# A change to a kernel

A Trainium2 kernel in raw Bass for eight cores. Each change is traced through the code before it is run; then its result is given, and at the end why.

## The inputs

The reference program's inputs, by name, type and shape, before any split over the cores:

~~~text
x: float32 [8, 256, 256]
ctx_1024: float32 [8, 77, 256]
g_xattn: float32 [2]
g_ffn: float32 [2]
L0_xattn_Wq: float32 [256, 256]
L0_xattn_Wk: float32 [256, 256]
L0_xattn_Wv: float32 [256, 256]
L0_xattn_Wo: float32 [256, 256]
L0_ffn_w1: float32 [1024, 256]
L0_ffn_b1: float32 [1024]
L0_ffn_w2: float32 [256, 1024]
L0_ffn_b2: float32 [256]
L1_xattn_W_q: float32 [256, 256]
L1_xattn_W_kv: float32 [256, 512]
L1_xattn_W_proj: float32 [256, 256]
L1_ffn_router_w: float32 [8, 256]
L1_ffn_router_b: float32 [8]
L1_ffn_expert_w: float32 [8, 256, 256]
L1_ffn_expert_b: float32 [8, 256]
~~~

## The kernel

This version passes the check below. Parts that the changes do not touch are left out, as marked.

~~~python
from contextlib import ExitStack
import concourse.bass as bass
from concourse import mybir
import numpy as np
F32 = mybir.dt.float32
F16 = mybir.dt.float16
BF16 = mybir.dt.bfloat16
ALU = mybir.AluOpType
ACT = mybir.ActivationFunctionType
AX = mybir.AxisListType
CORES = 8
P = 128
S, D = 256, 256
T, C = S // P, D // P
KEYS = 77
H, HD = 16, 16
F = 1024
FC = F // P
E = 8
HALF = 512
STRIPES = 4
STRIPE = P // STRIPES
# ... lines 23 to 25 left out
HK = H * KEYS
PC = -(-HK // P)
VH = 3
VW = HD + 1
FIRST_HEAD = [min(P * c // KEYS, H - VH) for c in range(PC)]
# ... lines 31 to 36 stand in the diff
XCLIP = EPS * EPS
HCLIP = EPS * EPS ** 0.5
IDENT, KMASK, VMASK, RANK = 0, P, P + 2 * 8, P + 2 * 8 + PC * VH
CTX = RANK + E
WK0 = CTX + C * KEYS
PACK_A = WK0 + C * D
class Attention:
    def __init__(self, sb, sem, layer, t, banks, x_in, before=None):
        n = f"a{layer}t{t}_"
        self.layer, self.t, self.banks, self.x_in = layer, t, banks, x_in
        self.score_bank = (2, 3, 0, 1) if t == 0 else (0, 1, 2, 3)
# ... lines 48 to 51 left out
        self.centred = sb(n + "centred", [P, D])
        self.xT = sb(n + "xT", [P, C, P])
# ... lines 54 to 60 stand in the diff
        self.x_out = sb(n + "x_out", [P, D])
        n = f"a{t}_"
        self.s_stats = before.s_stats if before else sem(n + "stats_steps")
        self.s_rstd = before.s_rstd if before else sem(n + "rstd_ready")
        self.s_xT_psum = before.s_xT_psum if before else sem(n + "xT_psum")
        self.s_xT = before.s_xT if before else sem(n + "xT_ready")
        self.s_q_psum = before.s_q_psum if before else sem(n + "q_psum")
        self.s_qT = before.s_qT if before else sem(n + "qT_ready")
        self.s_scores = before.s_scores if before else sem(n + "scores_psum")
        self.s_max = before.s_max if before else sem(n + "max_ready")
# ... lines 71 to 78 stand in the diff
        self.s_headsT = before.s_headsT if before else sem(n + "headsT_ready")
        self.s_out_psum = before.s_out_psum if before else sem(n + "out_psum")
        self.s_x_out = before.s_x_out if before else sem(n + "x_out_ready")
    def nth(self, n, steps=1):
        return self.layer * steps + n
    def bank(self, g):
        return self.banks[self.score_bank[g]]
class FeedForward:
    def __init__(self, sb, sem, t, banks):
        n = f"f{t}_"
        self.t, self.banks = t, banks
# ... lines 90 to 93 left out
        self.centred = sb(n + "centred", [P, D])
        self.absmax = sb(n + "absmax", [P, 1])
# ... lines 96 to 101 stand in the diff
        self.sumsq = sb(n + "sumsq", [P, 2])
        self.hmax = sb(n + "hmax", [P, 2])
# ... lines 104 to 115 left out
        self.s_xm = sem(n + "xm_ready")
# ... lines 117 to 123 stand in the diff
        self.s_undo = sem(n + "undo_steps")
# ... lines 125 to 134 left out
        self.t, self.banks, self.spare = t, banks, spare
# ... lines 136 to 140 left out
        self.xT = sb(n + "xT", [P, C, P])
# ... lines 142 to 159 left out
        self.s_router = sem(n + "router_psum")
# ... lines 161 to 170 left out
def flamingo_kernel(nc, x, pack_a, wq0, wv0, wo0, w1, w2, layer1, experts, g_xattn, g_ffn, b1, b2,
                    router_w, router_b, expert_b, out):
    ctx = ExitStack()
    with ctx:
        def sb(n, shape, dt=F32):
            return ctx.enter_context(nc.sbuf_tensor(n, shape, dt))
        def sem(n):
            return ctx.enter_context(nc.semaphore(n))
        psum = [ctx.enter_context(nc.psum_tensor(f"bank{t}", [P, STRIPES, HALF], F32)) for t in range(T)]
        banks = [[psum[t][:, i, :] for i in range(STRIPES)] for t in range(T)]
        x_in = [sb(f"x_in{t}", [P, D]) for t in range(T)]
        first = sb("first", [P, PACK_A])
        ident = first[:, IDENT:IDENT + P]
        key_mask = [first[:, KMASK + 8 * n:KMASK + 8 * (n + 1)] for n in range(2)]
        value_mask = first[:, VMASK:VMASK + PC * VH]
# ... lines 186 to 194 left out
        wo = [wo0_sb, layer1_sb[:, 3, :, :]]
# ... lines 196 to 202 stand in the diff
        eb_sb = sb("eb_sb", [E, D])
        ones = sb("ones", [P, P])
        warm = sb("warm", [P, 64], BF16)
        pick = sb("pick", [KEYS, 3 * KEYS], F16)
        v_parts = sb("v_parts", [KEYS, 2, D], F16)
        minus_half = sb("minus_half", [P, 1])
        minus_magic = sb("minus_magic", [P, 1])
        seen = sb("seen", [P, 1])
# ... lines 211 to 217 stand in the diff
        w12_t = sb("w12_t", [P, 2, FC * D], BF16)
        w1t = w12_t[:, 0, :].rearrange("p (c f) -> p c f", c=C)
        w2t = w12_t[:, 1, :].rearrange("p (f d) -> p f d", f=FC)
        ew_high = sb("ew_high", [P, C, E, D], F16)
        ew_low = sb("ew_low", [P, C, E, D], F16)
        A0 = [Attention(sb, sem, 0, t, banks[t], x_in[t]) for t in range(T)]
        all_scores = [psum[t][:, :, 0:C * SK].rearrange("p g (o n) -> p g o n", o=C) for t in range(T)]
        FF = [FeedForward(sb, sem, t, banks[t]) for t in range(T)]
        A1 = [Attention(sb, sem, 1, t, banks[t], FF[t].x_out, A0[t]) for t in range(T)]
        EX = [Experts(sb, sem, t, banks[t], banks[0][2 + t]) for t in range(T)]
        s_x = [sem(f"x_loaded{t}") for t in range(T)]
        (s_first, s_wq0, s_wv0, s_wo0, s_w1, s_w2, s_layer1, s_ew0, s_ew1, s_gates_in, s_small) = (
# ... lines 230 to 236 stand in the diff
        s_k = [sem(f"k_blocks_ready{n}") for n in range(2)]
        s_v_psum = [sem(f"v_rows_psum{n}") for n in range(2)]
        s_v = [sem(f"v_blocks_ready{n}") for n in range(2)]
        s_v_ones = sem("v_ones_ready")
# ... lines 241 to 243 left out
        s_v_high = [sem(f"v_high{n}") for n in range(2)]
        s_v_low = [sem(f"v_low{n}") for n in range(2)]
        s_abs = [sem(f"abs_summed{n + 1}") for n in range(2)]
        s_abs_psum = [sem(f"abs_psum{n + 1}") for n in range(2)]
        s_mean = [sem(f"weight_mean_steps{n + 1}") for n in range(2)]
# ... lines 249 to 251 left out
        s_v1_copy = sem("values1_copied")
# ... lines 253 to 256 left out
        PIECES = abs_sum.shape[2]
# ... lines 258 to 262 left out
        def _(sp):
            sp.dma_start(x_in[0][:, :], x[0:P, :]).then_inc(s_x[0], 16)
            sp.dma_start(first[:, :], pack_a).then_inc(s_first, 16)
            sp.dma_start(x_in[1][:, :], x[P:S, :]).then_inc(s_x[1], 16)
            sp.dma_start(wq0_sb[:, :, :].rearrange("p c n -> p (c n)"), wq0).then_inc(s_wq0, 16)
            sp.dma_start(wv0_sb[:, :, :].rearrange("p c n -> p (c n)"), wv0).then_inc(s_wv0, 16)
            sp.dma_start(w12[:, 0, :], w1).then_inc(s_w1, 16)
            sp.dma_start(gates[:, 0:2], g_xattn.partition_broadcast(P)).then_inc(s_gates_in, 16)
            sp.dma_start(gates[:, 2:4], g_ffn.partition_broadcast(P)).then_inc(s_gates_in, 16)
# ... lines 272 to 278 stand in the diff
            sp.dma_start(eb_sb[:, :], expert_b).then_inc(s_small, 16)
            for c, done in enumerate((s_ew0, s_ew1)):
                sp.dma_start(ew[:, c, :, :].rearrange("p e n -> p (e n)"), experts[c]).then_inc(done, 16)
            for t in range(T):
                sp.wait_ge(EX[t].s_acc, E + 1)
                sp.dma_start(out[t * P:(t + 1) * P, :], EX[t].acc[0][:, :]).then_inc(EX[t].s_out, 16)
# ... lines 285 to 287 left out
        def _(pe):
            def keys(n, dst):
                pe.wait_ge((s_first, s_layer1)[n], 16)
                for o in range(C):
                    for k in range(C):
                        mm = pe.matmul(dst[o], wk[n][:, k, o * P:(o + 1) * P], ctx1[:, k, :],
                                       start=(k == 0), stop=(k == C - 1))
                    mm.then_inc(s_k_psum[n], 1)
            def values(n, dst):
                pe.wait_ge((s_wv0, s_layer1)[n], 16)
# ... lines 298 to 312 stand in the diff
                    mm = pe.transpose(dst[:, c * P:(c + 1) * P], src[:, c * P:(c + 1) * P], ident)
                mm.then_inc(done, 1)
            def query_turn(a):
                pe.wait_ge(a.s_stats, a.nth(3, 4))
                turn(a.centred, a.banks[0], a.s_xT_psum)
            def query(a):
                pe.wait_ge((s_wq0, s_layer1)[a.layer], 16)
                pe.wait_ge(a.s_xT, a.nth(1))
                for o in range(C):
                    for k in range(C):
                        mm = pe.matmul(a.banks[1][:, o * P:(o + 1) * P], wq[a.layer][:, k, o * P:(o + 1) * P],
                                       a.xT[:, k, :], start=(k == 0), stop=(k == C - 1))
                mm.then_inc(a.s_q_psum, 1)
            def scores(a):
# ... lines 327 to 335 stand in the diff
                        pe.matmul(all_scores[a.t][:, g, o, :], a.qT[rows, o, :],
                                  k_blocks[a.layer][rows, o, :, :].rearrange("p h k -> p (h k)"),
                                  start=True, stop=True, tile_position=(g * STRIPE, 0)).then_inc(a.s_scores, 1)
            def probs_turn(a):
                for b in range(3):
                    chunks = range(4 * b, min(4 * b + 4, PC))
                    last_row = min(P * (chunks[-1] + 1), HK) - 1
                    pe.wait_ge(s_fixed, 6)
                    pe.wait_ge(a.s_shifted, a.nth(C, C))
                    pe.wait_ge(a.s_probs, a.nth(last_row // OK + 1, C))
# ... lines 346 to 367 stand in the diff
            def attn_out(a):
                pe.wait_ge((s_wo0, s_layer1)[a.layer], 16)
                pe.wait_ge(a.s_headsT, a.nth(1))
                for c in range(C):
                    mm = pe.matmul(a.bank(1)[:, 0:D], a.headsT[:, c, :], wo[a.layer][:, c, :],
                                   start=(c == 0), stop=(c == C - 1))
                mm.then_inc(a.s_out_psum, 1)
# ... lines 375 to 392 stand in the diff
                    for n in range(4):
                        at = half * HALF + n * P
                        mm = pe.transpose(f.banks[half][:, n * P:(n + 1) * P], f.hm[:, at:at + P], ident)
                    mm.then_inc(f.s_hmT_psum, 1)
            def ff_out(f):
                pe.wait_ge(s_tern[1], PIECES)
                for c in range(FC):
# ... lines 400 to 403 left out
                    mm = pe.matmul(f.banks[2][:, 0:D], f.hqT[:, c, :], w2t[:, c, :], start=(c == 0), stop=(c == FC - 1))
                mm.then_inc(f.s_y_psum, 1)
            def expert_turn(e):
# ... lines 407 to 417 stand in the diff
            def bias(e):
                pe.wait_ge(e.s_mixT, 1)
                pe.wait_ge(s_small, SMALL)
                pe.matmul(e.banks[1][:, 0:D], e.mixT[:, :], eb_sb[:, :], start=True, stop=True).then_inc(e.s_bias_psum, 1)
            def expert_pair(e, g):
# ... lines 423 to 426 left out
                dst = e.pair_bank(g)
                for n, (xs, ws) in enumerate(((e.xT_high, ew_high), (e.xT_high, ew_low), (e.xT_low, ew_high))):
# ... lines 429 to 435 left out
                    for c in range(C):
                        mm = pe.matmul(dst[:, :], xs[:, c, :], ws[:, c, 2 * g:2 * g + 2, :].rearrange("p e o -> p (e o)"),
                                       start=(n == 0 and c == 0), stop=(n == 2 and c == C - 1))
                mm.then_inc(e.s_pair, 1)
            def keep_warm(n, bank):
                for _ in range(n):
                    pe.matmul(bank[0:64, :], warm[:, :], warm[:, :].unsqueeze(1).to_broadcast([P, HALF // 64, 64]),
                              start=True, stop=True)
            pe.wait_ge(s_fixed, 1)
            keep_warm(13, banks[1][1])
            pe.wait_ge(s_first, 16)
            query_turn(A0[0])
            keys(0, [banks[1][2 + o][:, 0:KEYS] for o in range(C)])
            query(A0[0])
            keep_warm(1, banks[1][1])
            query_turn(A0[1])
            keep_warm(1, banks[1][1])
# ... lines 453 to 470 stand in the diff
            attn_out(A0[1])
# ... lines 472 to 480 stand in the diff
            keep_warm(1, banks[1][3])
# ... lines 482 to 488 stand in the diff
            query_turn(A1[0])
            ff_out(FF[1])
            query(A1[0])
            keep_warm(3, banks[1][3])
            scores(A1[0])
            query_turn(A1[1])
            query(A1[1])
# ... lines 496 to 508 stand in the diff
            heads_turn(A1[1])
            router(EX[0])
            attn_out(A1[1])
            expert_pair(EX[0], 0)
# ... lines 513 to 519 left out
            expert_pair(EX[1], 0)
            expert_pair(EX[1], 1)
            mix_turn(EX[1])
            expert_pair(EX[1], 2)
            keep_warm(1, banks[0][0])
            bias(EX[1])
            expert_pair(EX[1], 3)
        @block.scalar
        def _(act):
            def copy(dst, src, **more):
                return nc.scalar.activation(dst, src, ACT.Copy, **more)
            def turned(a):
                act.wait_ge(a.s_xT_psum, a.nth(1))
                copy(a.xT[:, :, :].rearrange("p c s -> p (c s)"), a.banks[0][:, 0:D]).then_inc(a.s_xT, 1)
# ... lines 534 to 548 left out
            def soft(a, g):
                if g == 0:
                    act.wait_ge(a.s_rstd, a.nth(1))
# ... lines 552 to 562 stand in the diff
            def value_high(n, src):
                act.wait_ge(s_v_nat[n], 1)
                copy(v_parts[:, 0, :], src[0:KEYS, 0:D]).then_inc(s_v_high[n], 1)
# ... lines 566 to 570 left out
            def ternary(n, i):
                act.wait_ge(s_fixed, 4)
                act.wait_ge(s_round[n], i + 1)
                nc.scalar.activation(piece(w12_t, n, i), piece(w12_r, n, i), ACT.Sign,
                                     bias=minus_magic[:, 0:1]).then_inc(s_tern[n], 1)
# ... lines 576 to 592 stand in the diff
                nc.scalar.activation(w12[:, 0, f.t * F + half * HALF:f.t * F + (half + 1) * HALF], f.hid[:, at], ACT.Square,
                                     accum_out=f.sumsq[:, half:half + 1]).then_inc(f.s_gel, 1)
            def hidden_turned(f):
                act.wait_ge(f.s_hmT_psum, 1)
                copy(f.hqT[:, 0:4, :].rearrange("p c s -> p (c s)"), f.banks[0][:, :], bias=-MAGIC).then_inc(f.s_hqT_act, 1)
# ... lines 598 to 622 left out
            gate_tanh()
# ... lines 624 to 640 stand in the diff
            ternary(1, 2)
            ternary(0, 1)
            heads_turned(A0[1])
            ternary(0, 2)
            ternary(1, 3)
# ... lines 646 to 656 stand in the diff
            expert_high(1)
            gelu(FF[1], 0)
# ... lines 659 to 665 stand in the diff
            query(A1[0])
# ... lines 667 to 669 left out
            query(A1[1])
# ... lines 671 to 684 stand in the diff
            router(EX[0])
# ... lines 686 to 692 left out
        def _(dve):
# ... lines 694 to 700 left out
            def key_blocks(src):
                for o in range(C):
# ... lines 703 to 713 stand in the diff
            def norm(a):
                statistics(a.x_in[:, :], a, a.nth(0, 4))
                V.tensor_scalar(a.centred[:, :], a.x_in[:, :], a.mean_var[:, 0:1], None, ALU.subtract).then_inc(a.s_stats, 1)
                V.tensor_scalar(a.var_eps[:, :], a.mean_var[:, 1:2], EPS, None, ALU.add).then_inc(a.s_stats, 1)
# ... lines 718 to 723 left out
            def row_max(a, o):
                dve.wait_ge(a.s_scores, a.nth(C * STRIPES, C * STRIPES))
                V.tensor_reduce(a.row_max[:, 8 * o:8 * (o + 1)].rearrange("p (g h) -> p g h", h=SH), got(a, o),
                                AX.X, ALU.max).then_inc(a.s_max, 1)
            def shift(a, o):
                dve.wait_ge(a.s_max, a.nth(o + 1, C))
# ... lines 730 to 738 stand in the diff
                V.reciprocal(a.den_inv[:, :], got[:, :, HD]).then_inc(a.s_heads, 1)
                dve.wait_ge(a.s_heads, a.nth(1, 2))
                V.tensor_tensor(a.heads[:, :].rearrange("p (h d) -> p h d", h=H), got[:, :, 0:HD],
                                a.den_inv[:, :].unsqueeze(2).to_broadcast([P, H, HD]), ALU.mult).then_inc(a.s_heads, 1)
            def attn_out(a):
                dve.wait_ge(a.s_out_psum, a.nth(1))
# ... lines 745 to 747 left out
            def weight_mean(n, src):
                dve.wait_ge(s_abs_psum[n], 1)
                at = slice(n, n + 1)
                V.tensor_reduce(w_sum[:, at], src, AX.X, ALU.add).then_inc(s_mean[n], 1)
                dve.wait_ge(s_mean[n], 1)
                V.tensor_scalar(w_mean[:, at], w_sum[:, at], 1.0 / (F * D), EPS, ALU.mult, ALU.max).then_inc(s_mean[n], 1)
                dve.wait_ge(s_mean[n], 2)
                V.reciprocal(w_inv[:, at], w_mean[:, at]).then_inc(s_mean[n], 1)
                if n == 0:
                    V.tensor_copy(w_deq[:, at], w_mean[:, at]).then_inc(s_mean[n], 1)
                else:
                    dve.wait_ge(s_gate, 1)
                    V.tensor_scalar(w_deq[:, at], w_mean[:, at], gates[:, 2:3], None, ALU.mult).then_inc(s_mean[n], 1)
# ... lines 761 to 765 left out
            def ff_step(f):
# ... lines 767 to 771 left out
                V.reciprocal(f.step_inv[:, :], f.step[:, :]).then_inc(f.s_scale, 1)
            def ff_round(f):
                dve.wait_ge(f.s_scale, 3)
                V.tensor_scalar(f.xm[:, :], f.centred[:, :], f.step_inv[:, 0:1], MAGIC, ALU.mult, ALU.add).then_inc(f.s_xm, 1)
            def ff_undo(f):
                dve.wait_ge(s_mean[0], 4)
# ... lines 778 to 791 stand in the diff
                                apply_absolute_value=True).then_inc(f.s_hscale, 1)
            def hidden_step(f, half):
                dve.wait_ge(f.s_hscale, half * 2 + 1)
                if half == 0:
                    V.tensor_scalar(f.hstep[:, 0:1], f.hmax[:, 0:1], HCLIP, 1.0 / LEVELS, ALU.max, ALU.mult).then_inc(f.s_hscale, 1)
# ... lines 797 to 801 left out
            def hidden_round(f):
                dve.wait_ge(f.s_hscale, 5)
                for half in range(2):
                    at = slice(half * HALF, (half + 1) * HALF)
                    V.tensor_scalar(f.hm[:, at], f.hid[:, at], f.hstep_inv[:, 0:1], MAGIC, ALU.mult, ALU.add).then_inc(f.s_hm, 1)
            def hidden_norm(f):
                dve.wait_ge(f.s_gel, 4)
                V.tensor_scalar(f.hsum[:, :], f.sumsq[:, 0:1], f.sumsq[:, 1:2], F * EPS, ALU.add, ALU.add).then_inc(f.s_hsum, 1)
            def hidden_undo(f):
# ... lines 811 to 817 stand in the diff
                dve.wait_ge(f.s_hmT_psum, 2)
                V.tensor_scalar(f.hqT[:, 4:8, :].rearrange("p c s -> p (c s)"), f.banks[1][:, :], -MAGIC, None,
# ... lines 820 to 826 stand in the diff
            def expert_stats(e):
                dve.wait_ge(A1[e.t].s_x_out, A1[e.t].nth(1))
                statistics(A1[e.t].x_out[:, :], e)
                V.tensor_scalar(e.var_eps[:, :], e.mean_var[:, 1:2], EPS, None, ALU.add).then_inc(e.s_stats, 1)
# ... lines 831 to 858 left out
            def add_expert(e, n):
# ... lines 860 to 865 left out
                before = e.acc[(step - 1) % 2] if step else A1[e.t].x_out
# ... lines 867 to 879 left out
            dve.wait_ge(s_first, 16)
# ... lines 881 to 884 left out
            row_max(A0[0], 0)
# ... lines 886 to 907 stand in the diff
            ff_step(FF[0])
            attn_out(A0[1])
            ff_round(FF[0])
# ... lines 911 to 918 stand in the diff
            hidden_step(FF[0], 0)
# ... lines 920 to 929 stand in the diff
            hidden_max(FF[1], 1)
# ... lines 931 to 944 left out
            shift(A1[0], 0)
# ... lines 946 to 956 stand in the diff
            heads(A1[1])
# ... lines 958 to 985 left out
        def _(pool):
# ... lines 987 to 1010 left out
            def weight_round(n, i):
                pool.wait_ge(s_mean[n], 3)
                G.tensor_scalar(piece(w12_r, n, i), piece(w12, n, i), w_inv[:, n:n + 1], MAGIC, ALU.mult,
                                ALU.add).then_inc(s_round[n], 1)
            def key_blocks():
                pool.wait_ge(s_pair_mask, 2)
                pool.wait_ge(s_k1_copy, 1)
# ... lines 1018 to 1026 stand in the diff
                root(a.rstd, a.var_eps, a.s_stats, a.nth(4, 4), a.s_rstd)
            gate_b2()
# ... lines 1029 to 1042 left out
            root(FF[0].hnorm, FF[0].hsum, FF[0].s_hsum, 1, FF[0].s_norm)
            key_blocks()
# ... lines 1045 to 1051 stand in the diff
            expert_low(2)
            expert_scale(3)
# ... lines 1054 to 1071 left out
        for row in range(P):
            cst[row, KMASK + 8 * n + row // HD] = SCALES[n]
    for c in range(PC):
        for row in range(P):
# ... lines 1076 to 1108 left out
~~~

## The check

Each version is built for the chip and then run in the instruction-level simulator with its race detector on. The run must end, and the outputs must be finite and agree with the reference within bounds. A version can fail by a data race, a semaphore race, a deadlock, NaN or inf, wrong values, a read of memory that it has not written, or a refusal by the build. The simulator fills memory that was never written with NaN and refuses most reads of bytes that still belong to an earlier tile. The race detector takes semaphore waits and drains, with what follows from them, as order. Queue order serves between TensorE's matmuls and transposes, except in the row-tile case below; on another engine it does not order a compute instruction's write after an earlier compute instruction's read, whatever the distance. It also counts as data races, when nothing orders them, two engines on one PSUM bank and 32-partition quadrant, reads included; two matmuls from different row tiles of one tiling mode into one bank and quadrant; and two Pool instructions in which different Q7 cores both read or both write the same 16 partitions, the cores being counted from each operand's start partition. A wait on an engine's compute instruction covers its earlier compute instructions. Most reads of SBUF or PSUM bytes last written under another tensor's name are refused, padding included.

## Change 1, to the kernel above

~~~diff
--- before.py
+++ after.py
@@ -31,6 +31,7 @@
 EPS = 1e-5
 MAGIC = 12582912.0
 WSCALE = 1024.0
+PSCALE = 16384.0
 WARM_UP = 8
 SCALES = (HD ** -0.5, 1.0 / HD ** -0.5)
 LEVELS = 127.0
@@ -54,7 +55,7 @@
         self.qT = sb(n + "qT", [P, C, P])
         self.row_max = sb(n + "row_max", [P, H])
         self.probs = before.probs if before else sb(n + "probs", [P, PC * P])
-        self.probsT = before.probsT if before else sb(n + "probsT", [P, PC, P])
+        self.probsT = before.probsT if before else sb(n + "probsT", [P, 2, PC, P], F16)
         self.den_inv = sb(n + "den_inv", [P, H])
         self.heads = sb(n + "heads", [P, D])
         self.headsT = sb(n + "headsT", [P, C, P])
@@ -71,8 +72,8 @@
         self.s_shifted = before.s_shifted if before else sem(n + "shifted_ready")
         self.s_probs = before.s_probs if before else sem(n + "probs_ready")
         self.s_probsT_psum = before.s_probsT_psum if before else sem(n + "probsT_psum")
-        self.s_probsT_act = before.s_probsT_act if before else sem(n + "probsT_by_act")
-        self.s_probsT_dve = before.s_probsT_dve if before else sem(n + "probsT_by_dve")
+        self.s_probsT_high = before.s_probsT_high if before else sem(n + "probsT_high_ready")
+        self.s_probsT_low = before.s_probsT_low if before else sem(n + "probsT_low_ready")
         self.s_heads_psum = before.s_heads_psum if before else sem(n + "heads_psum")
         self.s_heads = before.s_heads if before else sem(n + "heads_steps")
         self.s_headsT_psum = before.s_headsT_psum if before else sem(n + "headsT_psum")
@@ -96,6 +97,7 @@
         self.step = sb(n + "step", [P, 1])
         self.step_inv = sb(n + "step_inv", [P, 1])
         self.undo = sb(n + "undo", [P, 2])
+        self.undo_invT = sb(n + "undo_invT", [STRIPE + 1, P])
         self.xm = sb(n + "xm", [P, D])
         self.xqT = sb(n + "xqT", [P, C, P], BF16)
         self.hid = sb(n + "hid", [P, F])
@@ -117,7 +119,6 @@
         self.s_xmT_psum = sem(n + "xmT_psum")
         self.s_xqT = sem(n + "xqT_ready")
         self.s_h_psum = sem(n + "h_psum")
-        self.s_hid = sem(n + "hid_ready")
         self.s_gel = sem(n + "gelus_and_squares")
         self.s_hsum = sem(n + "hsum_ready")
         self.s_hscale = sem(n + "hscale_steps")
@@ -196,7 +197,7 @@
         w12 = sb("w12", [P, 2, FC * D])
         ew = sb("ew", [P, C, E, D])
         gates = sb("gates", [P, 4])
-        b1_sb = sb("b1_sb", [P, F])
+        b1_rows = sb("b1_rows", [STRIPE + 1, HALF])
         b2_sb = sb("b2_sb", [P, D])
         rw_sb = sb("rw_sb", [P, C, E])
         rb_sb = sb("rb_sb", [1, E])
@@ -211,7 +212,7 @@
         table = sb("table", [P, 3])
         pair_mask = sb("pair_mask", [P, 2, SH])
         k_blocks = [sb(f"k_blocks{n}", [P, C, SH, KEYS]) for n in range(2)]
-        v_blocks = [sb(f"v_blocks{n}", [P, PC, VH, VW]) for n in range(2)]
+        v_blocks = [sb(f"v_blocks{n}", [P, 2, PC, VH, VW], F16) for n in range(2)]
         abs_sum = sb("abs_sum", [P, 2, 4])
         w_sum, w_mean, w_inv, w_deq = (sb(n, [P, 2]) for n in ("w_sum", "w_mean", "w_inv", "w_deq"))
         w12_r = sb("w12_r", [P, 2, FC * D])
@@ -230,7 +231,7 @@
             sem(n) for n in ("first_loaded", "wq0_loaded", "wv0_loaded", "wo0_loaded", "w1_loaded", "w2_loaded",
                              "layer1_loaded", "experts_loaded0", "experts_loaded1", "gates_loaded",
                              "small_loaded"))
-        SMALL = 5 * 16
+        SMALL = 6 * 16
         s_fixed = sem("fixed_ready")
         s_gate = sem("gates_ready")
         s_k_psum = [sem(f"k_psum{n}") for n in range(2)]
@@ -272,7 +273,9 @@
             sp.dma_start(wo0_sb[:, :, :].rearrange("p c n -> p (c n)"), wo0).then_inc(s_wo0, 16)
             sp.dma_start(w12[:, 1, :], w2).then_inc(s_w2, 16)
             sp.dma_start(layer1_sb[:, :, :, :].rearrange("p w c n -> p (w c n)"), layer1).then_inc(s_layer1, 16)
-            sp.dma_start(b1_sb[:, :], b1.partition_broadcast(P)).then_inc(s_small, 16)
+            for half in range(2):
+                sp.dma_start(b1_rows[half * STRIPE:half * STRIPE + 1, :],
+                             b1[half * HALF:(half + 1) * HALF].rearrange("(a f) -> a f", a=1)).then_inc(s_small, 16)
             sp.dma_start(b2_sb[:, :], b2.partition_broadcast(P)).then_inc(s_small, 16)
             sp.dma_start(rw_sb[:, :, :].rearrange("p c e -> p (c e)"), router_w).then_inc(s_small, 16)
             sp.dma_start(rb_sb[:, :], router_b.rearrange("(a e) -> a e", a=1)).then_inc(s_small, 16)
@@ -298,15 +301,14 @@
                 for k in range(C):
                     mm = pe.matmul(dst[0:KEYS, 0:D], ctx1[:, k, :], wv[n][:, k, :], start=(k == 0), stop=(k == C - 1))
                 mm.then_inc(s_v_nat[n], 1)
-            def value_rows(n, dst):
+            def value_rows(n, half, dst):
                 pe.wait_ge(s_pick, 3)
-                pe.wait_ge(s_v_low[n], 1)
+                pe.wait_ge((s_v_high, s_v_low)[half][n], 1)
                 for c in range(PC):
                     at = P * c % KEYS
                     h = FIRST_HEAD[c]
-                    for half in range(2):
-                        mm = pe.matmul(dst[:, c * VH * HD:(c + 1) * VH * HD], pick[:, at:at + P],
-                                       v_parts[:, half, h * HD:(h + VH) * HD], start=(half == 0), stop=(half == 1))
+                    mm = pe.matmul(dst[:, c * VH * HD:(c + 1) * VH * HD], pick[:, at:at + P],
+                                   v_parts[:, half, h * HD:(h + VH) * HD], start=True, stop=True)
                 mm.then_inc(s_v_psum[n], 1)
             def turn(src, dst, done):
                 for c in range(C):
@@ -327,9 +329,9 @@
                 pe.wait_ge(a.s_qT, a.nth(1))
                 pe.wait_ge(s_k[a.layer], C)
                 if a.layer == 0 and a.t == 1:
-                    pe.wait_ge(s_v[0], 1)
-                if a.layer == 1 and a.t == 0:
-                    pe.wait_ge(s_v1_copy, 1)
+                    pe.wait_ge(s_v[0], 2)
+                if a.layer == 1:
+                    pe.wait_ge(s_v1_copy, 2)
                 for o in range(C):
                     for g in range(STRIPES):
                         rows = slice(g * STRIPE, (g + 1) * STRIPE)
@@ -346,22 +348,22 @@
                     for n, c in enumerate(chunks):
                         mm = pe.transpose(a.bank(b)[:, n * P:(n + 1) * P], a.probs[:, c * P:(c + 1) * P], ident)
                     mm.then_inc(a.s_probsT_psum, 1)
-            def weigh(a, chunks=range(PC)):
-                pe.wait_ge(s_v[a.layer], 1)
-                pe.wait_ge(s_v_ones, 2)
-                for c in chunks:
-                    if c == 0:
-                        pe.wait_ge(a.s_probsT_act, a.nth(1, 2))
-                    if c == 4:
-                        pe.wait_ge(a.s_probsT_dve, a.nth(1))
-                    if c == 8:
-                        pe.wait_ge(a.s_probsT_act, a.nth(2, 2))
-                    h = FIRST_HEAD[c]
-                    mm = pe.matmul(a.bank(3)[:, h * VW:(h + VH) * VW], a.probsT[:, c, :],
-                                   v_blocks[a.layer][:, c, :, :].rearrange("p h w -> p (h w)"),
-                                   start=(c == 0), stop=(c == PC - 1), skip_group_check=True)
-                    if c == PC - 1:
-                        mm.then_inc(a.s_heads_psum, 1)
+            def weigh(a, b):
+                if b == 0:
+                    pe.wait_ge(s_v[a.layer], 2)
+                    pe.wait_ge(s_v_ones, 4)
+                chunks = range(4 * b, min(4 * b + 4, PC))
+                for part, parts_of_v in ((0, (0, 1)), (1, (0,))):
+                    pe.wait_ge((a.s_probsT_high, a.s_probsT_low)[part], a.nth(b + 1, 3))
+                    for c in chunks:
+                        h = FIRST_HEAD[c]
+                        for v in parts_of_v:
+                            mm = pe.matmul(a.bank(3)[:, h * VW:(h + VH) * VW], a.probsT[:, part, c, :],
+                                           v_blocks[a.layer][:, v, c, :, :].rearrange("p h w -> p (h w)"),
+                                           start=(c == 0 and part == 0 and v == 0), stop=(c == PC - 1 and part == 1),
+                                           skip_group_check=True)
+                if b == 2:
+                    mm.then_inc(a.s_heads_psum, 1)
             def heads_turn(a):
                 pe.wait_ge(a.s_heads, a.nth(2, 2))
                 turn(a.heads, a.bank(0), a.s_headsT_psum)
@@ -375,18 +377,32 @@
             def weight_sum(n, dst):
                 pe.wait_ge(s_fixed, 3)
                 pe.wait_ge(s_abs[n], PIECES)
+                if n == 0:
+                    pe.wait_ge(A0[0].s_probsT_low, 3)
+                else:
+                    pe.wait_ge(s_mean[0], 1)
                 pe.matmul(dst, ones[:, :], abs_sum[:, n, :], start=True, stop=True).then_inc(s_abs_psum[n], 1)
             def ff_turn(f):
                 pe.wait_ge(f.s_xm, 1)
+                if f.t == 0:
+                    pe.wait_ge(s_mean[1], 1)
                 turn(f.xm, f.banks[0], f.s_xmT_psum)
+            def undo_turn(f):
+                pe.wait_ge(f.s_undo, 2)
+                pe.transpose(f.banks[2][0:STRIPE + 1, 0:P], f.undo[:, 1:2].to_broadcast([P, STRIPE + 1]),
+                             ident).then_inc(f.s_xmT_psum, 1)
             def hidden(f):
-                pe.wait_ge(f.s_xqT, 1)
+                pe.wait_ge(f.s_xqT, 2)
                 pe.wait_ge(s_tern[0], PIECES)
                 for half in range(2):
                     for k in range(C):
-                        mm = pe.matmul(f.banks[1 + half][:, :], f.xqT[:, k, :], w1t[:, k, half * HALF:(half + 1) * HALF],
-                                       start=(k == 0), stop=(k == C - 1))
-                    mm.then_inc(f.s_h_psum, 1)
+                        pe.matmul(f.banks[1 + half][:, :], f.xqT[:, k, :], w1t[:, k, half * HALF:(half + 1) * HALF],
+                                  start=(k == 0), stop=False)
+                pe.wait_ge(s_small, SMALL)
+                for half in range(2):
+                    row = slice(half * STRIPE, half * STRIPE + 1)
+                    pe.matmul(f.banks[1 + half][:, :], f.undo_invT[row, :], b1_rows[row, :], start=False, stop=True,
+                              tile_position=(half * STRIPE, 0)).then_inc(f.s_h_psum, 1)
             def hidden_turn(f):
                 for half in range(2):
                     pe.wait_ge(f.s_hm, half + 1)
@@ -407,11 +423,12 @@
                 pe.wait_ge(e.s_stats, 4)
                 turn(e.xn, e.banks[0], e.s_xT_psum)
             def router(e):
+                pe.wait_ge(s_small, SMALL)
+                pe.matmul(e.banks[1][:, 0:E], ones[0:1, :], rb_sb[:, :], start=True, stop=False)
                 pe.wait_ge(e.s_xT, 1)
-                pe.wait_ge(s_small, SMALL)
                 for c in range(C):
-                    pe.matmul(e.banks[1][:, 0:E], e.xT[:, c, :], rw_sb[:, c, :], start=(c == 0), stop=False)
-                pe.matmul(e.banks[1][:, 0:E], ones[0:1, :], rb_sb[:, :], start=False, stop=True).then_inc(e.s_router, 1)
+                    mm = pe.matmul(e.banks[1][:, 0:E], e.xT[:, c, :], rw_sb[:, c, :], start=False, stop=(c == C - 1))
+                mm.then_inc(e.s_router, 1)
             def mix_turn(e):
                 pe.wait_ge(e.s_route, 8)
                 pe.transpose(e.banks[1][0:E, 0:P], e.mix[:, :], ident).then_inc(e.s_mixT_psum, 1)
@@ -453,18 +470,21 @@
             scores(A0[0])
             values(0, banks[1][3])
             query(A0[1])
-            value_rows(0, banks[1][2])
+            value_rows(0, 0, banks[1][2])
+            value_rows(0, 1, banks[1][3])
             scores(A0[1])
             probs_turn(A0[0])
             keep_warm(1, banks[0][1])
-            weight_sum(0, A0[0].bank(3)[:, H * VW:H * VW + PIECES])
-            pe.wait_ge(s_mean[0], 1)
-            weigh(A0[0])
+            weigh(A0[0], 0)
+            weigh(A0[0], 1)
+            weigh(A0[0], 2)
             probs_turn(A0[1])
-            weight_sum(1, banks[0][A0[0].score_bank[2]][:, D:D + PIECES])
+            weight_sum(0, banks[0][0][:, D:D + PIECES])
+            weight_sum(1, banks[0][0][:, D:D + PIECES])
             heads_turn(A0[0])
-            weigh(A0[1])
-            pe.wait_ge(s_mean[1], 1)
+            weigh(A0[1], 0)
+            weigh(A0[1], 1)
+            weigh(A0[1], 2)
             attn_out(A0[0])
             heads_turn(A0[1])
             keep_warm(1, banks[0][1])
@@ -472,9 +492,11 @@
             pe.wait_ge(A0[0].s_x_out, 1)
             keys(1, [banks[0][3][:, o * KEYS:(o + 1) * KEYS] for o in range(C)])
             ff_turn(FF[0])
+            undo_turn(FF[0])
             hidden(FF[0])
             values(1, banks[1][3][:, 0:D])
             ff_turn(FF[1])
+            undo_turn(FF[1])
             hidden(FF[1])
             keep_warm(3, banks[0][1])
             hidden_turn(FF[0])
@@ -482,7 +504,8 @@
             ff_out(FF[0])
             keep_warm(3, banks[1][3])
             pe.wait_ge(s_k1_copy, 1)
-            value_rows(1, banks[0][3])
+            value_rows(1, 0, banks[0][3])
+            value_rows(1, 1, banks[1][3])
             keep_warm(1, banks[1][3])
             hidden_turn(FF[1])
             keep_warm(1, banks[1][3])
@@ -496,13 +519,16 @@
             keep_warm(3, banks[1][3])
             scores(A1[1])
             probs_turn(A1[0])
-            weigh(A1[0], range(4))
-            weigh(A1[0], range(4, PC))
+            weigh(A1[0], 0)
+            weigh(A1[0], 1)
+            weigh(A1[0], 2)
             keep_warm(1, banks[0][0])
             probs_turn(A1[1])
             heads_turn(A1[0])
             attn_out(A1[0])
-            weigh(A1[1])
+            weigh(A1[1], 0)
+            weigh(A1[1], 1)
+            weigh(A1[1], 2)
             keep_warm(2, banks[0][0])
             expert_turn(EX[0])
             keep_warm(1, banks[1][2])
@@ -552,11 +578,11 @@
                 act.wait_ge(a.s_shifted, a.nth(g + 1, C))
                 nc.scalar.activation(a.probs[:, g * OK:(g + 1) * OK], a.probs[:, g * OK:(g + 1) * OK], ACT.Exp,
                                      scale=a.rstd[:, 0:1]).then_inc(a.s_probs, 1)
-            def probs_turned(a, b):
+            def probs_high(a, b):
                 act.wait_ge(a.s_probsT_psum, a.nth(b + 1, 3))
                 n = min(4, PC - 4 * b)
-                copy(a.probsT[:, 4 * b:4 * b + n, :].rearrange("p c s -> p (c s)"),
-                     a.bank(b)[:, 0:n * P]).then_inc(a.s_probsT_act, 1)
+                copy(a.probsT[:, 0, 4 * b:4 * b + n, :].rearrange("p c s -> p (c s)"),
+                     a.bank(b)[:, 0:n * P], scale=PSCALE).then_inc(a.s_probsT_high, 1)
             def heads_turned(a):
                 act.wait_ge(a.s_headsT_psum, a.nth(1))
                 copy(a.headsT[:, :, :].rearrange("p c s -> p (c s)"), a.bank(0)[:, 0:D]).then_inc(a.s_headsT, 1)
@@ -576,17 +602,22 @@
             def key_copy():
                 act.wait_ge(s_k_psum[1], C)
                 copy(keys1, banks[0][3][:, 0:C * KEYS]).then_inc(s_k1_copy, 1)
-            def value_copy():
-                act.wait_ge(s_v_psum[1], 1)
-                copy(v_blocks[1][:, :, :, 0:HD].rearrange("p c h d -> p (c h) d"),
-                     banks[0][3][:, 0:PC * VH * HD].rearrange("p (c d) -> p c d", d=HD)).then_inc(s_v1_copy, 1)
+            def value_copy(half):
+                act.wait_ge(s_v_psum[1], half + 1)
+                copy(v_blocks[1][:, half, :, :, 0:HD].rearrange("p c h d -> p (c h) d"),
+                     banks[half][3][:, 0:PC * VH * HD].rearrange("p (c d) -> p c d", d=HD)).then_inc(s_v1_copy, 1)
             def ff_turned(f):
                 act.wait_ge(f.s_xmT_psum, 1)
                 copy(f.xqT[:, :, :].rearrange("p c s -> p (c s)"), f.banks[0][:, 0:D], bias=-MAGIC).then_inc(f.s_xqT, 1)
+            def undo_turned(f):
+                act.wait_ge(f.s_xmT_psum, 2)
+                copy(f.undo_invT[:, :], f.banks[2][0:STRIPE + 1, 0:P]).then_inc(f.s_xqT, 1)
             def gelu(f, half):
-                act.wait_ge(f.s_hid, half + 1)
+                act.wait_ge(f.s_h_psum, half + 1)
+                act.wait_ge(f.s_undo, 1)
                 at = slice(half * HALF, (half + 1) * HALF)
-                nc.scalar.activation(f.hid[:, at], f.hid[:, at], ACT.Gelu).then_inc(f.s_gel, 1)
+                nc.scalar.activation(f.hid[:, at], f.banks[1 + half][:, :], ACT.Gelu,
+                                     scale=f.undo[:, 0:1]).then_inc(f.s_gel, 1)
             def square(f, half):
                 act.wait_ge(f.s_gel, half + 1)
                 at = slice(half * HALF, (half + 1) * HALF)
@@ -624,17 +655,19 @@
             soft(A0[0], 1)
             weight_abs(0, 2)
             weight_abs(0, 3)
-            probs_turned(A0[0], 0)
-            probs_turned(A0[0], 2)
+            probs_high(A0[0], 0)
+            probs_high(A0[0], 1)
+            probs_high(A0[0], 2)
             soft(A0[1], 0)
             weight_abs(1, 0)
             weight_abs(1, 1)
             soft(A0[1], 1)
             weight_abs(1, 2)
             weight_abs(1, 3)
-            probs_turned(A0[1], 0)
+            probs_high(A0[1], 0)
+            probs_high(A0[1], 1)
             ternary(0, 0)
-            probs_turned(A0[1], 2)
+            probs_high(A0[1], 2)
             heads_turned(A0[0])
             ternary(1, 0)
             ternary(1, 1)
@@ -646,11 +679,13 @@
             expert_high(0)
             ternary(0, 3)
             ff_turned(FF[0])
+            undo_turned(FF[0])
             gelu_table()
             gelu(FF[0], 0)
             value_high(1, banks[1][3][:, 0:D])
             gelu(FF[0], 1)
             ff_turned(FF[1])
+            undo_turned(FF[1])
             square(FF[0], 0)
             key_copy()
             square(FF[0], 1)
@@ -659,7 +694,8 @@
             gelu(FF[1], 1)
             hidden_turned(FF[0])
             square(FF[1], 0)
-            value_copy()
+            value_copy(0)
+            value_copy(1)
             hidden_turned(FF[1])
             square(FF[1], 1)
             turned(A1[0])
@@ -671,14 +707,16 @@
             exp_table()
             soft(A1[0], 0)
             soft(A1[0], 1)
-            probs_turned(A1[0], 0)
-            probs_turned(A1[0], 2)
+            probs_high(A1[0], 0)
+            probs_high(A1[0], 1)
+            probs_high(A1[0], 2)
             soft(A1[1], 0)
             soft(A1[1], 1)
             heads_turned(A1[0])
-            probs_turned(A1[1], 0)
+            probs_high(A1[1], 0)
+            probs_high(A1[1], 1)
             expert_high(4)
-            probs_turned(A1[1], 2)
+            probs_high(A1[1], 2)
             expert_high(5)
             expert_turned(EX[0])
             heads_turned(A1[1])
@@ -703,11 +741,16 @@
                     dve.wait_ge(s_k_psum[0], o + 1)
                     V.tensor_tensor(k_blocks[0][:, o, :, :], src[o].unsqueeze(1).to_broadcast([P, SH, KEYS]),
                                     pair_mask[:, 0, :].unsqueeze(2).to_broadcast([P, SH, KEYS]), ALU.mult).then_inc(s_k[0], 1)
-            def value_blocks(src):
-                dve.wait_ge(s_v_psum[0], 1)
-                V.tensor_tensor(v_blocks[0][:, :, :, 0:HD].rearrange("p c h d -> p (c h) d"),
+            def value_blocks(half, src):
+                dve.wait_ge(s_v_psum[0], half + 1)
+                V.tensor_tensor(v_blocks[0][:, half, :, :, 0:HD].rearrange("p c h d -> p (c h) d"),
                                 src[:, 0:PC * VH * HD].rearrange("p (c d) -> p c d", d=HD),
                                 value_mask.unsqueeze(2).to_broadcast([P, PC * VH, HD]), ALU.mult).then_inc(s_v[0], 1)
+            def value_ones():
+                dve.wait_ge(s_first, 16)
+                for n in range(2):
+                    V.memset(v_blocks[n][:, 1, :, :, HD].rearrange("p c h -> p (c h)"), 0.0).then_inc(s_v_ones, 1)
+                    V.tensor_copy(v_blocks[n][:, 0, :, :, HD].rearrange("p c h -> p (c h)"), value_mask).then_inc(s_v_ones, 1)
             def value_low(n, src):
                 dve.wait_ge(s_v_high[n], 1)
                 V.tensor_tensor(v_parts[:, 1, :], src[0:KEYS, 0:D], v_parts[:, 0, :], ALU.subtract).then_inc(s_v_low[n], 1)
@@ -730,9 +773,13 @@
                 V.tensor_tensor(a.probs[:, o * OK:(o + 1) * OK].rearrange("p (g h k) -> p g h k", g=STRIPES, h=SH), got(a, o),
                                 a.row_max[:, 8 * o:8 * (o + 1)].rearrange("p (g h) -> p g h", h=SH).unsqueeze(3)
                                 .to_broadcast([P, STRIPES, SH, KEYS]), ALU.subtract).then_inc(a.s_shifted, 1)
-            def probs_turned(a):
-                dve.wait_ge(a.s_probsT_psum, a.nth(2, 3))
-                V.tensor_copy(a.probsT[:, 4:8, :].rearrange("p c s -> p (c s)"), a.bank(1)[:, :]).then_inc(a.s_probsT_dve, 1)
+            def probs_low(a, b):
+                dve.wait_ge(a.s_probsT_high, a.nth(b + 1, 3))
+                n = min(4, PC - 4 * b)
+                V.scalar_tensor_tensor(a.probsT[:, 1, 4 * b:4 * b + n, :].rearrange("p c s -> p (c s)"),
+                                       a.bank(b)[:, 0:n * P], PSCALE,
+                                       a.probsT[:, 0, 4 * b:4 * b + n, :].rearrange("p c s -> p (c s)"),
+                                       ALU.mult, ALU.subtract).then_inc(a.s_probsT_low, 1)
             def heads(a):
                 dve.wait_ge(a.s_heads_psum, a.nth(1))
                 got = a.bank(3)[:, 0:H * VW].rearrange("p (h w) -> p h w", h=H)
@@ -778,14 +825,8 @@
                 dve.wait_ge(f.s_norm, 1)
                 dve.wait_ge(f.s_scale, 2)
                 V.tensor_scalar(f.undo[:, 0:1], f.step[:, :], f.norm[:, 0:1], w_deq[:, 0:1], ALU.mult, ALU.mult).then_inc(f.s_undo, 1)
-            def hidden(f, half):
-                dve.wait_ge(f.s_h_psum, half + 1)
-                if half == 0:
-                    dve.wait_ge(f.s_undo, 1)
-                    dve.wait_ge(s_small, SMALL)
-                at = slice(half * HALF, (half + 1) * HALF)
-                V.scalar_tensor_tensor(f.hid[:, at], f.banks[1 + half][:, :], f.undo[:, 0:1], b1_sb[:, at],
-                                       ALU.mult, ALU.add).then_inc(f.s_hid, 1)
+                dve.wait_ge(f.s_undo, 1)
+                V.reciprocal(f.undo[:, 1:2], f.undo[:, 0:1]).then_inc(f.s_undo, 1)
             def hidden_max(f, half):
                 dve.wait_ge(f.s_gel, half + 1)
                 V.tensor_reduce(f.hmax[:, half:half + 1], f.hid[:, half * HALF:(half + 1) * HALF], AX.X, ALU.max,
@@ -811,7 +852,7 @@
                 dve.wait_ge(s_mean[1], 4)
                 dve.wait_ge(f.s_hscale, 4)
                 V.tensor_scalar(f.hundo[:, 0:1], f.hstep[:, 1:2], w_deq[:, 1:2], F ** 0.5, ALU.mult, ALU.mult).then_inc(f.s_undo, 1)
-                dve.wait_ge(f.s_undo, 2)
+                dve.wait_ge(f.s_undo, 3)
                 dve.wait_ge(f.s_norm, 2)
                 V.tensor_scalar(f.hundo[:, 1:2], f.hundo[:, 0:1], f.hnorm[:, 0:1], None, ALU.mult).then_inc(f.s_undo, 1)
             def hidden_turned(f):
@@ -820,7 +861,7 @@
                                 ALU.add).then_inc(f.s_hqT_dve, 1)
             def ff_out(f):
                 dve.wait_ge(f.s_y_psum, 1)
-                dve.wait_ge(f.s_undo, 3)
+                dve.wait_ge(f.s_undo, 4)
                 dve.wait_ge(f.s_x_bias, 1)
                 V.scalar_tensor_tensor(f.x_out[:, :], f.banks[2][:, 0:D], f.hundo[:, 1:2], f.x_bias[:, :],
                                        ALU.mult, ALU.add).then_inc(f.s_x_out, 1)
@@ -886,22 +927,25 @@
             shift(A0[0], 0)
             value_low(0, banks[1][3])
             row_max(A0[0], 1)
-            dve.wait_ge(s_first, 16)
-            for n in range(2):
-                V.tensor_copy(v_blocks[n][:, :, :, HD].rearrange("p c h -> p (c h)"), value_mask).then_inc(s_v_ones, 1)
-            value_blocks(banks[1][2])
+            value_ones()
+            value_blocks(0, banks[1][2])
+            value_blocks(1, banks[1][3])
             shift(A0[0], 1)
             for a in A0:
                 V.memset(a.probs[:, HK:], 0.0).then_inc(s_fixed, 1)
             row_max(A0[1], 0)
             row_max(A0[1], 1)
             shift(A0[1], 0)
-            weight_mean(0, A0[0].bank(3)[:, H * VW:H * VW + PIECES])
-            probs_turned(A0[0])
+            weight_mean(0, banks[0][0][:, D:D + PIECES])
+            probs_low(A0[0], 0)
+            probs_low(A0[0], 1)
+            probs_low(A0[0], 2)
             shift(A0[1], 1)
             heads(A0[0])
-            probs_turned(A0[1])
-            weight_mean(1, banks[0][A0[0].score_bank[2]][:, D:D + PIECES])
+            probs_low(A0[1], 0)
+            probs_low(A0[1], 1)
+            probs_low(A0[1], 2)
+            weight_mean(1, banks[0][0][:, D:D + PIECES])
             heads(A0[1])
             attn_out(A0[0])
             ff_norm(FF[0], A0[0].x_out)
@@ -911,8 +955,6 @@
             ff_norm(FF[1], A0[1].x_out)
             ff_undo(FF[0])
             ff_step(FF[1])
-            hidden(FF[0], 0)
-            hidden(FF[0], 1)
             ff_round(FF[1])
             hidden_max(FF[0], 0)
             ff_undo(FF[1])
@@ -920,10 +962,8 @@
             hidden_max(FF[0], 1)
             value_low(1, banks[1][3][:, 0:D])
             hidden_step(FF[0], 1)
-            hidden(FF[1], 0)
             hidden_norm(FF[0])
             hidden_round(FF[0])
-            hidden(FF[1], 1)
             hidden_max(FF[1], 0)
             hidden_turned(FF[0])
             hidden_step(FF[1], 0)
@@ -946,11 +986,15 @@
             shift(A1[0], 1)
             row_max(A1[1], 0)
             row_max(A1[1], 1)
-            probs_turned(A1[0])
+            probs_low(A1[0], 0)
+            probs_low(A1[0], 1)
+            probs_low(A1[0], 2)
             shift(A1[1], 0)
             shift(A1[1], 1)
             heads(A1[0])
-            probs_turned(A1[1])
+            probs_low(A1[1], 0)
+            probs_low(A1[1], 1)
+            probs_low(A1[1], 2)
             attn_out(A1[0])
             expert_stats(EX[0])
             expert_norm(EX[0])
@@ -1018,9 +1062,9 @@
                 for o in range(C):
                     G.tensor_tensor(k_blocks[1][:, o, :, :], keys1[:, o * KEYS:(o + 1) * KEYS].unsqueeze(1).to_broadcast([P, SH, KEYS]),
                                     pair_mask[:, 1, :].unsqueeze(2).to_broadcast([P, SH, KEYS]), ALU.mult).then_inc(s_k[1], 1)
-            def value_blocks():
-                pool.wait_ge(s_v1_copy, 1)
-                own = v_blocks[1][:, :, :, 0:HD].rearrange("p c h d -> p (c h) d")
+            def value_blocks(half):
+                pool.wait_ge(s_v1_copy, half + 1)
+                own = v_blocks[1][:, half, :, :, 0:HD].rearrange("p c h d -> p (c h) d")
                 G.tensor_tensor(own, own, value_mask.unsqueeze(2).to_broadcast([P, PC * VH, HD]), ALU.mult).then_inc(s_v[1], 1)
             pool.wait_ge(s_fixed, 2)
             for a in A0:
@@ -1045,7 +1089,8 @@
             root(FF[1].hnorm, FF[1].hsum, FF[1].s_hsum, 1, FF[1].s_norm)
             root(A1[0].rstd, A1[0].var_eps, A1[0].s_stats, A1[0].nth(4, 4), A1[0].s_rstd)
             root(A1[1].rstd, A1[1].var_eps, A1[1].s_stats, A1[1].nth(4, 4), A1[1].s_rstd)
-            value_blocks()
+            value_blocks(0)
+            value_blocks(1)
             expert_scale(1)
             expert_low(1)
             expert_scale(2)
~~~

### Trace

1. Hunks in order, facts only.
- `PSCALE = 16384.0` added.
- `probsT` goes from `[P, PC, P]` F32 to `[P, 2, PC, P]` F16. Semaphores `s_probsT_act/dve` become `s_probsT_high/low`.
- `undo_invT` `[33, P]` added per FF; `s_hid` removed.
- `b1_sb [P, F]` becomes `b1_rows [33, 512]`.
- `v_blocks` becomes `[P, 2, PC, VH, VW]` F16.
- `SMALL` goes from 80 to 96, and the b1 load becomes two DMAs.
- `value_rows` runs per half, with one matmul per chunk.
- `scores` waits `s_v[0]` 2 and `s_v1_copy` 2.
- `weigh(a, b)` uses high and low parts.
- `weight_sum` gains waits; `ff_turn` gains a wait; `undo_turn` is new; `hidden` adds b1 by matmul; `router` is reordered.
- PE order: `weight_sum(0)` moves behind `weigh(A0[0], 2)` and `probs_turn(A0[1])`, into `banks[0][0]` columns D on. `value_rows(1, 1)` goes to `banks[1][3]`.
- ACT: `probs_high`, two-half `value_copy`, `undo_turned`, gelu straight from PSUM.
- DVE: `value_blocks` by half, `value_ones`, `probs_low`, a second undo step; `hidden` removed; `s_undo` waits become 3 and 4; new order of calls.
- Pool: `value_blocks` by half.

2. Space. PC = ceil(1232/128) = 10. `probsT` was 10·128·4 = 5120 bytes and is now 2·10·128·2 = 5120. `v_blocks` was 10·51·4 = 2040 and is now 2·10·51·2 = 2040. `b1` falls from 4096 to 2048, and two `undo_invT` add 512 each. The total shrinks, so no overflow comes from here.

3. Operands. `probs_low` is a Vector op with one PSUM input (`a.bank(b)`) and one SBUF input. The Trainium skill's PSUM page allows at most one PSUM tensor input, so this stands. `value_rows` now writes 10·48 = 480 fp32 columns, inside one 512-column bank, with `start=True` on disjoint columns and no accumulation. The `has_written` clear is therefore harmless. Each b1 DMA increments by 16, so there are six increments for `SMALL` = 96. Rows 0 and 32 of `b1_rows` are the only rows read, and both are written.

4. Layer 0 values. Does PE overwrite a bank still being read? `value_rows(0, 0, banks[1][2])` follows `scores(A0[0])`, which waits `s_k[0]` ≥ C, so the DVE key reads are done. `value_rows(0, 1, banks[1][3])` waits `s_v_low[0]`; DVE's `value_low` waited for `s_v_high`, so both readers of the raw values are done. `scores(A0[1])` waits `s_v[0]` 2, after both `value_blocks`. The sequence closes.

5. `value_ones` supplies four `s_v_ones` increments, the number `weigh` waits for. It writes column HD of both halves: zeros in half 1, the mask in half 0. Every byte of a chunk's 51 columns is thus written before `weigh` reads it.

6. The first softmax on PE. The printed order is `probs_turn(A0[0])`, `keep_warm(1, banks[0][1])`, `weigh(A0[0], 0)`, `weigh(A0[0], 1)`, `weigh(A0[0], 2)`, `probs_turn(A0[1])`, `weight_sum(0, ...)`. In `weigh(A0[0], 0)`, part 0 waits `s_probsT_high` ≥ nth(1, 3) = 1. ACT supplies that with `probs_high(A0[0], 0)`. Part 1 waits `s_probsT_low` ≥ 1, whose only increment is DVE's `probs_low`.

7. Does DVE reach `probs_low(A0[0], 0)`? Its printed order is `shift(A0[1], 0)`, then `weight_mean(0, banks[0][0][:, D:D + PIECES])`, then `probs_low(A0[0], 0)`, `1`, `2`. `weight_mean(0)` begins with `dve.wait_ge(s_abs_psum[0], 1)`. The producer of that increment is `weight_sum(0)` on PE: `.then_inc(s_abs_psum[n], 1)`.

8. PE must pass `weigh(A0[0], 0)` to reach `weight_sum(0)`, and stands there at `s_probsT_low` ≥ 1 with the semaphore at 0. Even without that, `weight_sum(0)` itself has `pe.wait_ge(A0[0].s_probsT_low, 3)`. DVE stands at `s_abs_psum[0]` ≥ 1 with the semaphore at 0, and the first `probs_low` is behind that wait in its own stream. PE waits for DVE and DVE waits for PE.

9. Could another increment break the cycle? `s_abs_psum[0]` is incremented only in `weight_sum`, called for n = 0 once, in its new place. In the old code `weight_sum(0)` preceded `weigh(A0[0])` on PE and did not wait for the transposed probabilities, so DVE's order was sound then. The change moved the PE call but left `weight_mean(0)` ahead of `probs_low`. Each engine runs its own instruction stream with its own program counter, as the Trainium skill's architecture page states, and a wait in DVE's stream precedes what is written after it. The cycle holds on every schedule.

10. Remaining places, briefly. The FF undo path: `undo_turn(FF[0])` writes `banks[0][2]`, `hidden` waits `s_xqT` 2 so ACT's read is done, then writes the bank. `s_undo` counts 1, 2 (`ff_undo`) and 3, 4 (`hidden_undo`), matching the waits. `keep_warm(3, banks[0][1])` follows `hidden(FF[1])`, whose wait on `s_xqT` of FF[1] covers ACT's two earlier gelu reads of FF[0]. These close.

11. A second fault: `value_rows(1, 1, banks[1][3])` is followed directly by `keep_warm(1, banks[1][3])`, which writes partitions 0 to 63 of all 512 columns. ACT's `value_copy(1)` reads that bank after `s_v_psum[1]` ≥ 2, and no wait stands between that read and the warm-up write. This would be a race on the bank and damaged values, but it lies in layer 1's preparation, after attention 0 and feed-forward 0 on PE. It is never reached.

12. Is there a race before the stall? Up to it, the new accesses are those of steps 4 and 5 and ACT's `probs_high`, which waits `s_probsT_psum`. ACT reads the bank that PE has finished, and DVE's second read never starts. None is found. The forecast is a hang: PE in `weigh(A0[0], 0)` on `s_probsT_low`, DVE in `weight_mean(0)` on `s_abs_psum[0]`. It is certain and ranks above the later bank race of step 11.

Verdict before the run: it deadlocks (chance of passing: 2 in 100).

### Result

The version deadlocked.

~~~text
DeadlockException: Deadlock detected!
simulate(): machine quiescent with 68 timeline(s) still parked — deadlock:
  core 0 I-1285: parked on SemWait { wait: SyncWait { sync_type: semaphore, id: 238, ant_name: Some("weight_mean_steps1"), wait_mode: sem_ge_imm, wait_value: Some(3), wait_reg: None }, receive_overhead_ns: 35 }
  core 0 I-199: parked on SemWait { wait: SyncWait { sync_type: semaphore, id: 112, ant_name: Some("a0_probsT_low_ready"), wait_mode: sem_ge_imm, wait_value: Some(1), wait_reg: None }, receive_overhead_ns: 29 }
[cut]
~~~

## Trying a fix

Steps 7 and 8 found it: `a0_probsT_low_ready` at 1 is PE in `weigh`; `weight_meansteps1` at 3 fits Pool's `weight_round(0, ...)`. `weight_mean(0)` belongs behind `heads(A0[0])`, before ACT's `ternary(0, 0)` is needed. Step 11's warm-up race, and its twin after `hidden_turn(FF[1])`, need `banks[0][1]`.

~~~diff
--- before.py
+++ after.py
@@ -507,7 +507,7 @@
             value_rows(1, 0, banks[0][3])
             value_rows(1, 1, banks[1][3])
-            keep_warm(1, banks[1][3])
+            keep_warm(1, banks[0][1])
             hidden_turn(FF[1])
-            keep_warm(1, banks[1][3])
+            keep_warm(1, banks[0][1])
             query_turn(A1[0])
             ff_out(FF[1])
@@ -937,5 +937,4 @@
             row_max(A0[1], 1)
             shift(A0[1], 0)
-            weight_mean(0, banks[0][0][:, D:D + PIECES])
             probs_low(A0[0], 0)
             probs_low(A0[0], 1)
@@ -943,4 +942,5 @@
             shift(A0[1], 1)
             heads(A0[0])
+            weight_mean(0, banks[0][0][:, D:D + PIECES])
             probs_low(A0[1], 0)
             probs_low(A0[1], 1)
~~~

DVE now gives PE the low parts and `shift(A0[1], 1)` before it waits for `weight_sum(0)`, and reaches the mean before `probs_low(A0[1], 2)`, whose ACT partner stands behind `ternary(0, 0)`. `banks[0][1]` is free once `ff_out(FF[0])` has its inputs, so the warm-ups harm no reader. The remaining risk is the bias matmuls on two row tiles, which share `s_h_psum`, and left-out Pool order. A pass is more likely than not. Chance of passing: 77 in 100.

The patched version passed the check.

The run confirms that the patched version ends with right values and no reported race; it was not run on a chip. It cures the fault and keeps every part of the change. Layer 0's first weight mean, and the Pool rounding behind it, give up their place ahead of `heads(A0[0])`. The semaphore that the text before the patch calls `weight_meansteps1` is `weight_mean_steps1` in the message. That `ff_out(FF[0])` frees `banks[0][1]` leans on its left-out waits. The two warm-up lines were not tested alone.

## Why change 1 failed

The deciding rule, from the code and the Trainium skill's architecture overview, is that each engine has its own instruction stream, and a wait delays all that stands behind it. Before the change, `weight_sum(0, ...)` ran ahead of `weigh(A0[0])` and waited for no transposed probabilities, so DVE could take the mean first. Neither count can arrive while both engines stand, so a chip would hang too.

The trace in hindsight. The forecast was right. Steps 6 to 8 decided it, and they hold; DVE's own wait is not in the lines shown. Recounted: 5120 and 2040 bytes, 480 columns, six loads for 96 and four `s_v_ones` increments all hold. Step 11's second fault follows from the code but was not run. It names the first `keep_warm(1, banks[1][3])` and leaves out the one after `hidden_turn(FF[1])`, which no printed wait holds behind `value_copy(1)` either. That second one races too: `hidden_norm(FF[1])`, which waits for a later ACT step than `value_copy(1)`, cannot stand ahead of `hidden_round(FF[1])`, since that step is behind ACT's `hidden_turned(FF[1])`. The patched version moves both to `banks[0][1]` and passes the race detector. Step 4 rested partly on left-out ACT lines for the call of `value_high(0, ...)`. Step 9's "only in `weight_sum`" holds for the printed lines. Step 12's list of new accesses before the stall is short: PE's part 0 matmuls of `weigh(A0[0], 0)` and the two b1 loads can run too, but the printed waits order the former and nothing before the stall reads the latter, so its finding stands.

To carry over. When a producer call is moved later on one engine, or gains a wait, walk the consumer engine's stream and check that its wait does not now stand ahead of work the producer's new predecessors need.
